# A change to a kernel

A Trainium2 kernel in raw Bass. Each change is traced through the code before it is run; then its result is given, and at the end why.

## The inputs

The reference program's inputs, by name, type and shape:

~~~text
x: float32 [2, 2048, 512]
cond_8: float32 [2, 8]
L0_cond_weight: float32 [8, 512, 512]
L0_cond_mask: float32 [512, 512]
L0_cond_bias: float32 [512]
L0_ffn_w_gate: float32 [2048, 512]
L0_ffn_w_up: float32 [2048, 512]
L0_ffn_w_down: float32 [512, 2048]
~~~

## The kernel

This version passes the check below. Parts that the changes do not touch are left out, as marked.

~~~python
from contextlib import ExitStack
import concourse.bass as bass
from concourse import mybir
F32 = mybir.dt.float32
BF16 = mybir.dt.bfloat16
F16 = mybir.dt.float16
ALU = mybir.AluOpType
ACT = mybir.ActivationFunctionType
AX = mybir.AxisListType
P = 128
BATCH, SEQ, HID, INNER, G = 2, 2048, 512, 2048, 8
TILES = BATCH * SEQ // P
HALF = TILES // BATCH
KH = HID // P
CH = INNER // 512
KI = INNER // P
PIECES = 4
T16 = P // G
BLOCKS = P // T16
EARLY = 6
FIRST = 3
XSLOTS = 8
LATE = TILES - 2
HSLOTS = 3
QSLOTS = 4
PLAIN = 8
SEEDED = 8
PAIR0 = SEEDED // 2
PAIR_END = LATE // 2
COND_C = 6
SUM_BANK = (7, 7, 7)
ROUND = 12582912.0
QMAX = 127.0
FLOOR = 1e-5
GATE, UP, MIX = 4, 0, 6
GA, GB, LAST = (4, 6, 0), (5, 7, 3), (6, 7, UP)
DOWN, UDOWN = 2, 3
PLAIN_BANK = GB[0], DOWN, LAST[0]
GFIRST = 3
GROUPS = HALF - GFIRST
GSTEP = 2 * GFIRST
USTEP = 10
UFIRST = (USTEP - GSTEP) // 2
LATE_SLICES = {(0, 1): (0, 0), (0, 2): (0, 1), (0, 3): (0, 2), (1, 0): (0, 3), (1, 1): (1, 0), (1, 2): (1, 1),
               (1, 3): (1, 2), (2, 0): (1, 3)}
PAIRS = HALF - 2
NB = HID // 2
def cond_bank(t):
    return t % 8 if t < PLAIN or t >= LATE else 2 * ((t // 2 - 7) % 3) + t % 2
def tiles_read(t):
    return t + 1 if t < PLAIN else PLAIN + t - LATE + 1
def apart(j):
    return isinstance(j, int) and j < UDOWN
def down_places(j):
    if apart(j):
        return (DOWN, slice(0, HID // 2)), (DOWN + 1, slice(0, HID // 2))
    return (DOWN, slice(0, HID // 2)), (DOWN, slice(HID // 2, HID))
def pair_banks(r):
    return cond_bank(2 * r), cond_bank(2 * r + 1)
KB = KI // 2
QBUF = 4
LOOP = range(3, 7)
def build(nc, xT, x, y_col, wcond, mask, bias, w_gate, w_up, w_down, out):
    with ExitStack() as ctx:
        def sb(name, shape, dt):
            return ctx.enter_context(nc.sbuf_tensor(name, shape, dt))
        def sem(name):
            return ctx.enter_context(nc.semaphore(name))
        tern_gate = sb("tern_gate", [P, CH, KH, 512], F16)
        tern_up = sb("tern_up", [P, CH, KH, 512], F16)
        tern_down = sb("tern_down", [P, KI, HID], F16)
        mask_sb = tern_down[:, :, :].rearrange("p a n -> p (a n)").bitcast(F32).rearrange("p (b k n) -> p b k n", b=BATCH, k=KH)
        w_bot = sb("w_bot", [P, BATCH, KH, HID], F32)
        qT = sb("qT", [P, TILES, KH, P], F16)
        xT_sb = sb("xT_sb", [P, XSLOTS, KH, P], F32)
        wc = sb("wc", [P, KH, BLOCKS, HID], F32)
        raw_a = wc[:, 0:2].rearrange("p k g n -> p (k g n)").rearrange("p (a n) -> p a n", a=PIECES)
        raw_b = wc[:, 2:4].rearrange("p k g n -> p (k g n)").rearrange("p (a n) -> p a n", a=PIECES)
        low = wc[:, 0:2].rearrange("p k g n -> p (k g n)")
        combo = low[:, 0:4096].bitcast(F16).rearrange("p (i k n) -> p i k n", i=4, k=KB)
        q2T = low[:, 4096:8192].bitcast(F16).rearrange("p (b k n) -> p b k n", b=QBUF, k=KI)
        area = wc[:, 2:4].rearrange("p k g n -> p (k g n)")
        prod = area[:, 0:4096].rearrange("p (b n) -> p b n", b=2)
        qsum = area[:, 4096:6144].bitcast(F16).rearrange("p (i k n) -> p i k n", i=4, k=KB)
        q2 = area[:, 6144:7168].bitcast(F16)
        silu = area[:, 7168:8192].rearrange("p (b n) -> p b n", b=2)
        post = w_bot[:, :].rearrange("p b k n -> p (b k n)")
        shared = post[:, 0:NB]
        gshared = post[:, 512:1536].rearrange("p (q n) -> p q n", q=2)
        gc22 = post[:, 1536:2560].rearrange("p (q n) -> p q n", q=2)
        gsum = post[:, 2560:3584].bitcast(F16).rearrange("p (b i k n) -> p b i k n", b=2, i=4, k=2)
        late = xT_sb[:, :].rearrange("p a k n -> p (a k n)")
        gsilu = late[:, 2048:4096].rearrange("p (q b n) -> p q b n", q=2, b=2)
        gcombo = [late[:, 0:2048].bitcast(F16).rearrange("p (i k n) -> p i k n", i=4, k=2), sb("gcombo", [P, 4, 2, 512], F16)]
        ucombo = ([area[:, 7168:8192].bitcast(F16).rearrange("p (i k n) -> p i k n", i=2, k=2)[:, i] for i in range(2)]
                  + [tern_gate[:, 2 + i, 0:2] for i in range(2)])
        ushared = post[:, 3584:4096]
        result = sb("result", [P, 2, HID], F32)
        bias_diff = sb("bias_diff", [P, NB], F32)
        x_res = sb("x_res", [P, 2, HID], F32)
        h_sb = sb("h_sb", [P, HSLOTS, HID], F32)
        q_sb = sb("q_sb", [P, QSLOTS, HID], F16)
        bias_sb = sb("bias_sb", [P, HID], F32)
        y_sb = sb("y_sb", [P, BATCH], F32)
        fold = sb("fold", [P, T16], F32)
        half_on = sb("half_on", [P, 2], F32)
        mix_w = sb("mix_w", [P, 3 * T16], F32)
        ident = sb("ident", [P, P], BF16)
        ones = sb("ones", [P, P], F32)
        abs_sum = sb("abs_sum", [P, 3, PIECES], F32)
        w_mean = sb("w_mean", [P, 4], F32)
        w_inv = sb("w_inv", [P, 4], F32)
        h_max = sb("h_max", [P, 8], F32)
        h_inv = sb("h_inv", [P, 8], F32)
        h_unit = sb("h_unit", [P, TILES], F32)
        gate_unit = sb("gate_unit", [P, TILES], F32)
        up_step = sb("up_step", [P, TILES], F32)
        out_unit = sb("out_unit", [P, TILES], F32)
        step_inv = sb("step_inv", [P, TILES], F32)
        p_floor = sb("p_floor", [P, TILES], F32)
        p_part = sb("p_part", [P, 2, 2], F32)
        p_max = sb("p_max", [P, 2], F32)
        p_inv = sb("p_inv", [P, 2], F32)
        p_scale = sb("p_scale", [P, 2], F32)
        warm = sb("warm", [P, 1], F32)
        cond_t0 = mask_sb[:, 0].rearrange("p k n -> p (k n)").rearrange("p (i k n) -> p i k n", i=4, k=2)
        shared0 = mask_sb[:, 1, 3].rearrange("p (b n) -> p b n", b=2)
        cond_t = gcombo[1].rearrange("p i k n -> p (i k n)").bitcast(F32).rearrange("p (i k n) -> p i k n", i=4, k=2)
        x_sum = [buf[:, :].rearrange("p b n -> p (b n)").rearrange("p (i k n) -> p i k n", i=4, k=2) for buf in (result, x_res)]
        cond_shared_sb = post[:, 0:512].rearrange("p (b n) -> p b n", b=2)
        x_tail = q_sb[:, :].rearrange("p a n -> p (a n)").bitcast(F32).rearrange("p (b n) -> p b n", b=2)
        ps = ctx.enter_context(nc.psum_tensor("ps", [P, 8, 512], F32))
        s_small = sem("s_small")
        s_bias = sem("s_bias")
        s_mask = [[sem(f"s_mask{b}_{k}") for k in range(KH)] for b in range(BATCH)]
        s_wc = [[sem(f"s_wc{k}_{i}") for i in range(4)] for k in range(KH)]
        s_raw = [[sem(f"s_raw{m}_{a}") for a in range(PIECES)] for m in range(3)]
        s_xT = [sem(f"s_xT{i}") for i in range(XSLOTS)]
        s_qT = [sem(f"s_qT{i}") for i in range(QSLOTS)]
        s_q2T = [sem(f"s_q2T{i}") for i in range(2)]
        s_xres = [sem(f"s_xres{i}") for i in range(2)]
        s_store = [sem(f"s_store{i}") for i in range(2)]
        ident_zero = sem("ident_zero")
        ident_ready = sem("ident_ready")
        fold_ready = sem("fold_ready")
        mix_w_ready = sem("mix_w_ready")
        half_ready = sem("half_ready")
        mix_psum = sem("mix_psum")
        half_copied = sem("half_copied")
        half_merged = sem("half_merged")
        w_bot0_ready = sem("w_bot0_ready")
        w_bot1_ready = sem("w_bot1_ready")
        abs_done = sem("abs_done")
        ones_ready = sem("ones_ready")
        abs_all_done = sem("abs_all_done")
        mean_step = sem("mean_step")
        scaled = sem("scaled")
        scaled_down = sem("scaled_down")
        clipped = sem("clipped")
        tern_done = sem("tern_done")
        cond_psum = sem("cond_psum")
        h_ready = sem("h_ready")
        h_col = sem("h_col")
        bias_diff_ready = sem("bias_diff_ready")
        cond_t_ready = [sem(f"cond_t_ready{b}") for b in range(BATCH)]
        x_sum_ready = sem("x_sum_ready")
        cond_seeded = sem("cond_seeded")
        cond_first = sem("cond_first")
        cond_copied = sem("cond_copied")
        cond_shared = sem("cond_shared")
        cond_shared_out = sem("cond_shared_out")
        cond_u2 = sem("cond_u2")
        cond_summed = sem("cond_summed")
        cond_u3 = sem("cond_u3")
        cond_c22 = sem("cond_c22")
        h_rounded = sem("h_rounded")
        q_ready = sem("q_ready")
        units_ready = sem("units_ready")
        gate_psum = sem("gate_psum")
        up_psum = sem("up_psum")
        silu_ready = sem("silu_ready")
        prod_ready = sem("prod_ready")
        part_ready = sem("part_ready")
        p_col = sem("p_col")
        p_rounded = sem("p_rounded")
        combo_ready = sem("combo_ready")
        sum_ready = sem("sum_ready")
        even_rounded = sem("even_rounded")
        sum3_ready = sem("sum3_ready")
        sum2_ready = sem("sum2_ready")
        ucombo_ready = sem("ucombo_ready")
        up_half_psum = sem("up_half_psum")
        gcombo_ready = [sem(f"gcombo_ready{q}") for q in range(2)]
        gsum_ready = sem("gsum_ready")
        group_psum = [sem(f"group_psum{q}") for q in range(3)]
        gshared_copied = [sem(f"gshared_copied{q}") for q in range(3)]
        gseed_copied = [sem(f"gseed_copied{q}") for q in range(3)]
        gseed_summed = [sem(f"gseed_summed{q}") for q in range(3)]
        gc22_done = [sem(f"gc22_done{q}") for q in range(3)]
        gsilu_ready = [sem(f"gsilu_ready{q}") for q in range(2)]
        shared_copied = sem("shared_copied")
        seed_copied = sem("seed_copied")
        c11_out = sem("c11_out")
        c12_out = sem("c12_out")
        c21_out = sem("c21_out")
        seed_summed = sem("seed_summed")
        c22_done = sem("c22_done")
        c22_scaled = sem("c22_scaled")
        unit_done = sem("unit_done")
        s_xtail = sem("s_xtail")
        s_last = sem("s_last")
        q2_ready = [sem(f"q2_ready{i}") for i in range(2)]
        down_psum = sem("down_psum")
        result_ready = sem("result_ready")
        plain_psum = sem("plain_psum")
        plain_scaled = sem("plain_scaled")
        last_ready = sem("last_ready")
        last_rounded = sem("last_rounded")
        tail_rounded = sem("tail_rounded")
        raws = [raw_a, raw_b, raw_a]
        abs_out = [tern_gate[:, :].rearrange("p c k n -> p c (k n)").bitcast(BF16),
                   tern_up[:, :].rearrange("p c k n -> p c (k n)").bitcast(BF16),
                   tern_down[:, :].rearrange("p (a k) n -> p a (k n)", a=PIECES).bitcast(BF16)]
        terns = [tern_gate[:, :].rearrange("p c k n -> p c (k n)"), tern_up[:, :].rearrange("p c k n -> p c (k n)"),
                 tern_down[:, :].rearrange("p (a k) n -> p a (k n)", a=PIECES)]
        def pair_shared(r):
            return shared0[:, r % 2] if 2 * r < HALF else cond_shared_sb[:, r % 2]
        block = ctx.enter_context(nc.Block())
        @block.sync
        def _(sp):
            def load_xT(t):
                if t >= XSLOTS:
                    sp.wait_ge(cond_psum, t - XSLOTS + 1)
                sp.dma_start(xT_sb[:, t % XSLOTS], xT[t]).then_inc(s_xT[t % XSLOTS], 16)
            def load_mask(b, k):
                sp.dma_start(mask_sb[:, b, k], mask[b, :, k]).then_inc(s_mask[b][k], 16)
            def load_wc(k):
                for i in range(4 if k > 0 else 0):
                    sp.dma_start(wc[:, k, 2 * i:2 * i + 2], wcond[k, :, 2 * i:2 * i + 2]).then_inc(s_wc[k][i], 16)
                load_mask(0, k)
            def load_raw(m, src, a):
                sp.dma_start(raws[m][:, a], src[a]).then_inc(s_raw[m][a], 16)
            def transpose_q(t):
                sp.wait_ge(q_ready, t + 1)
                sp.dma_start_transpose(qT[:, t], q_sb[:, t % QSLOTS]).then_inc(s_qT[t % QSLOTS], 16)
# ... lines 246 to 302 left out
            def transpose_q2(t):
                if t >= QBUF:
                    sp.wait_ge(down_psum, 7 * ((t - QBUF) // 2 + 1))
                for half in range(2):
                    sp.wait_ge(q2_ready[half], t + 1)
                    sp.dma_start_transpose(q2T[:, t % QBUF, KB * half:KB * half + KB, :],
                                           q2[:, 1024 * half:1024 * half + 1024]).then_inc(s_q2T[half], 16)
            def store(t):
                par = t % 2
                sp.wait_ge(result_ready, t + 1)
                sp.dma_start(out[t], result[:, par]).then_inc(s_store[par], 16)
                if t + 2 < LATE:
                    sp.dma_start(x_res[:, par], x[t + 2]).then_inc(s_xres[par], 16)
            for s in range(1, TILES):
                if s % 2 == 1 and s >= 5:
                    store(s - 5)
                    if s >= USTEP - 1:
                        transpose_q2(s - 1)
                    store(s - 4)
                if s % 2 == 0 or s < USTEP - 1:
                    transpose_q2(s - 1)
                if s in (2, 3):
# ... lines 325 to 327 left out
                        sp.wait_ge(s_qT[q], 16 * (TILES // QSLOTS))
                    for i in range(2):
                        sp.dma_start(x_tail[:, i], x[LATE + i]).then_inc(s_xtail, 16)
            transpose_q2(TILES - 1)
            store(LATE - 2)
            sp.wait_ge(last_ready, 1)
            sp.dma_start(out[LATE], h_sb[:, 0]).then_inc(s_last, 16)
            for half in range(2):
                cut = slice(NB * half, NB * half + NB)
                sp.wait_ge(last_ready, 2 + half)
                sp.dma_start(out[LATE + 1][:, cut], h_sb[:, 1, cut]).then_inc(s_last, 16)
            for par in range(2):
                sp.wait_ge(s_store[par], 16 * (LATE // 2))
            sp.wait_ge(s_last, 48)
        @block.gpsimd
        def _(pool):
            nc.gpsimd.memset(ident[:, :], 0.0).then_inc(ident_zero, 1)
            pool.wait_ge(ident_zero, 1)
            nc.gpsimd.affine_select(out=ident[:, :], in_=ident[:, :], compare_op=ALU.not_equal, fill=1.0, base=0,
                                    pattern=[[-1, P]], channel_multiplier=1).then_inc(ident_ready, 1)
            nc.gpsimd.memset(ones[:, :], 1.0).then_inc(ones_ready, 1)
            def combine_gate(q):
                combos, done = gcombo[q], gcombo_ready[q]
                pool.wait_ge(tern_done, PIECES)
                pool.wait_ge(cond_psum, LATE - 2 if q == 0 else LATE)
                for k in range(2):
                    b11, b12 = tern_gate[:, q, k], tern_gate[:, q + 2, k]
                    b21, b22 = tern_gate[:, q, 2 + k], tern_gate[:, q + 2, 2 + k]
                    nc.gpsimd.tensor_tensor(combos[:, 0, k], b12, b11, ALU.subtract).then_inc(done, 1)
                    nc.gpsimd.tensor_tensor(combos[:, 2, k], b22, b12, ALU.subtract).then_inc(done, 1)
                    pool.wait_ge(done, 4 * k + 1)
                    nc.gpsimd.tensor_tensor(combos[:, 1, k], b22, combos[:, 0, k], ALU.subtract).then_inc(done, 1)
                    pool.wait_ge(done, 4 * k + 3)
                    nc.gpsimd.tensor_tensor(combos[:, 3, k], b21, combos[:, 1, k], ALU.subtract).then_inc(done, 1)
            def combine_cond(b):
                b11, b12 = w_bot[:, b, 0:2, 0:NB], w_bot[:, b, 0:2, NB:HID]
                b21, b22 = w_bot[:, b, 2:4, 0:NB], w_bot[:, b, 2:4, NB:HID]
                combos, done = (cond_t0, cond_t)[b], cond_t_ready[b]
                pool.wait_ge((w_bot0_ready, w_bot1_ready)[b], KH)
                nc.gpsimd.tensor_tensor(combos[:, 0], b12, b11, ALU.subtract).then_inc(done, 1)
                nc.gpsimd.tensor_tensor(combos[:, 2], b22, b12, ALU.subtract).then_inc(done, 1)
                pool.wait_ge(done, 1)
                nc.gpsimd.tensor_tensor(combos[:, 1], b22, combos[:, 0], ALU.subtract).then_inc(done, 1)
                pool.wait_ge(done, 3)
                nc.gpsimd.tensor_tensor(combos[:, 3], b21, combos[:, 1], ALU.subtract).then_inc(done, 1)
            def apply_mask(k):
                pool.wait_ge(half_merged, 2 * k + 2)
                pool.wait_ge(s_mask[1][k], 16)
                nc.gpsimd.tensor_tensor(w_bot[:, 1, k], w_bot[:, 1, k], mask_sb[:, 1, k], ALU.mult).then_inc(w_bot1_ready, 1)
            def scale_piece(m, a):
                pool.wait_ge(mean_step, 3 * (m + 1))
                nc.gpsimd.tensor_scalar(raws[m][:, a], raws[m][:, a], w_inv[:, m:m + 1], ROUND, ALU.mult, ALU.add
                                        ).then_inc(scaled, 1)
            def pair_sum(r, i):
                s0, s1, n, sums = 2 * r % XSLOTS, 2 * r % XSLOTS + 1, r - PAIR0, x_sum[r % 2]
                a11, a12, a21, a22 = xT_sb[:, s0, 0:2], xT_sb[:, s0, 2:4], xT_sb[:, s1, 0:2], xT_sb[:, s1, 2:4]
                if i == 0:
                    for slot in (s0, s1):
                        pool.wait_ge(s_xT[slot], 16 * (2 * r // XSLOTS + 1))
                if n >= 2:
                    freed, count = ((cond_shared, n - 1), (cond_u2, n - 1), (cond_u3, n - 1), (cond_psum, 2 * r - 2))[i]
                    pool.wait_ge(freed, count)
                if i in (1, 3):
                    pool.wait_ge(x_sum_ready, 4 * n + (0, 1, 0, 2)[i])
                in0, in1, op = ((a21, a22, ALU.add), (sums[:, 0], a11, ALU.subtract), (a11, a21, ALU.subtract),
                                (a12, sums[:, 1], ALU.subtract))[i]
                nc.gpsimd.tensor_tensor(sums[:, i], in0, in1, op).then_inc(x_sum_ready, 1)
            def first_sums(r):
                pair_sum(r, 0)
                pair_sum(r, 1)
            def last_sums(r):
                pair_sum(r, 2)
                pair_sum(r, 3)
            combine_cond(0)
            for k in range(KH):
                apply_mask(k)
            first_sums(4)
            last_sums(4)
            first_sums(5)
            last_sums(5)
            combine_cond(1)
            first_sums(6)
            for a in range(PIECES):
                scale_piece(0, a)
                last_sums(6 + a)
                first_sums(7 + a)
            for a in range(PIECES):
                scale_piece(1, a)
                last_sums(10 + a)
                first_sums(11 + a)
            last_sums(14)
            b11, b12 = tern_down[:, 0:KB, 0:NB], tern_down[:, 0:KB, NB:HID]
            b21, b22 = tern_down[:, KB:KI, 0:NB], tern_down[:, KB:KI, NB:HID]
            pool.wait_ge(tern_done, 3 * PIECES)
            nc.gpsimd.tensor_tensor(combo[:, 0], b12, b11, ALU.subtract).then_inc(combo_ready, 1)
            nc.gpsimd.tensor_tensor(combo[:, 2], b22, b12, ALU.subtract).then_inc(combo_ready, 1)
            pool.wait_ge(combo_ready, 1)
            nc.gpsimd.tensor_tensor(combo[:, 1], b22, combo[:, 0], ALU.subtract).then_inc(combo_ready, 1)
            pool.wait_ge(combo_ready, 3)
            nc.gpsimd.tensor_tensor(combo[:, 3], b21, combo[:, 1], ALU.subtract).then_inc(combo_ready, 1)
            def unit_of(t):
                pool.wait_ge(p_col, 3 * t + 1)
                nc.gpsimd.tensor_scalar(out_unit[:, t:t + 1], p_max[:, t % 2:t % 2 + 1], up_step[:, t:t + 1], w_mean[:, 2:3],
                                        ALU.mult, ALU.mult).then_inc(unit_done, 1)
            def finish_first(j):
                pool.wait_ge(c11_out, j + 1)
                pool.wait_ge(c12_out, j + 1)
                pool.wait_ge(s_xres[0], 16 * j + 16)
                nc.gpsimd.tensor_tensor(result[:, 0], result[:, 0], x_res[:, 0], ALU.add).then_inc(result_ready, 1)
            def scale_c22(j):
                pool.wait_ge(c22_done, j + 1)
                nc.gpsimd.tensor_scalar(result[:, 1, NB:HID], result[:, 1, NB:HID], out_unit[:, 2 * j + 1:2 * j + 2], 1.0,
                                        ALU.mult, ALU.mult).then_inc(c22_scaled, 1)
            def finish_second(j):
                pool.wait_ge(c21_out, j + 1)
                pool.wait_ge(c22_scaled, j + 1)
                pool.wait_ge(s_xres[1], 16 * j + 16)
                nc.gpsimd.tensor_tensor(result[:, 1], result[:, 1], x_res[:, 1], ALU.add).then_inc(result_ready, 1)
            def finish_plain(i):
                pool.wait_ge(plain_scaled, i + 1)
                pool.wait_ge(s_xres[i], 16 * PAIRS + 16)
                nc.gpsimd.tensor_tensor(result[:, i], result[:, i], x_res[:, i], ALU.add).then_inc(result_ready, 1)
            def add_tiles(g, i):
                t0, t1, b = GSTEP + 2 * g, GSTEP + 2 * g + 1, g % 2
                a11, a12, a21, a22 = qT[:, t0, 0:2], qT[:, t0, 2:4], qT[:, t1, 0:2], qT[:, t1, 2:4]
                if i == 0:
                    if g == 0:
                        pool.wait_ge(cond_psum, TILES)
                        for q in range(QSLOTS):
                            pool.wait_ge(s_qT[q], 16 * ((LATE - 1 - q) // QSLOTS + 1))
                    if g == GROUPS - 1:
                        for q in range(QSLOTS):
                            pool.wait_ge(s_qT[q], 16 * (TILES // QSLOTS))
                    if g >= 2:
                        for q in range(2):
                            pool.wait_ge(group_psum[q], 7 * g - 7)
                    if g >= UFIRST + 2:
                        pool.wait_ge(group_psum[2], 7 * (g - UFIRST) - 7)
                if i in (1, 3):
                    pool.wait_ge(gsum_ready, 4 * g + (0, 1, 0, 2)[i])
                in0, in1, op = ((a21, a22, ALU.add), (gsum[:, b, 0], a11, ALU.subtract), (a11, a21, ALU.subtract),
                                (a12, gsum[:, b, 1], ALU.subtract))[i]
                nc.gpsimd.tensor_tensor(gsum[:, b, i], in0, in1, op).then_inc(gsum_ready, 1)
            def combine_up(k):
                b11, b12, b21, b22 = tern_up[:, 0, k], tern_up[:, 2, k], tern_up[:, 0, 2 + k], tern_up[:, 2, 2 + k]
                if k == 0:
                    pool.wait_ge(prod_ready, 4 * GSTEP)
                    pool.wait_ge(gate_psum, 4 * GSTEP)
                nc.gpsimd.tensor_tensor(ucombo[0][:, k], b12, b11, ALU.subtract).then_inc(ucombo_ready, 1)
                nc.gpsimd.tensor_tensor(ucombo[2][:, k], b22, b12, ALU.subtract).then_inc(ucombo_ready, 1)
                pool.wait_ge(ucombo_ready, 4 * k + 1)
                nc.gpsimd.tensor_tensor(ucombo[1][:, k], b22, ucombo[0][:, k], ALU.subtract).then_inc(ucombo_ready, 1)
                pool.wait_ge(ucombo_ready, 4 * k + 3)
                nc.gpsimd.tensor_tensor(ucombo[3][:, k], b21, ucombo[1][:, k], ALU.subtract).then_inc(ucombo_ready, 1)
            def third_sum(j):
                b0 = 2 * j % QBUF
                pool.wait_ge(sum_ready, 2 * j + 2)
                pool.wait_ge(down_psum, 7 * j - 2)
                nc.gpsimd.tensor_tensor(qsum[:, 3], q2T[:, b0, KB:KI], qsum[:, 1], ALU.subtract).then_inc(sum3_ready, 1)
            def second_sum(j):
                b0 = 2 * j % QBUF
                pool.wait_ge(down_psum, 7 * j - 1)
                nc.gpsimd.tensor_tensor(qsum[:, 2], q2T[:, b0, 0:KB], q2T[:, b0 + 1, 0:KB], ALU.subtract).then_inc(sum2_ready, 1)
            def round_half(t, half):
                pool.wait_ge(p_col, 3 * t + 3)
                cut = prod[:, 0, 1024 * half:1024 * half + 1024]
                nc.gpsimd.tensor_scalar(cut, cut, p_scale[:, 0:1], ROUND, ALU.mult, ALU.add).then_inc(even_rounded, 1)
            def convert_half(t, half):
                if t == LATE and half == 1:
                    pool.wait_ge(tail_rounded, 1)
                else:
                    pool.wait_ge(even_rounded, t - USTEP + 3 + half)
                pool.wait_ge(s_q2T[half], 16 * t)
                cut = slice(1024 * half, 1024 * half + 1024)
                nc.gpsimd.tensor_scalar(q2[:, cut], prod[:, 0, cut], -ROUND, 1.0, ALU.add, ALU.mult).then_inc(q2_ready[half], 1)
            for t in range(USTEP - 1):
                if t % 2 == 0:
                    if GSTEP - 2 <= t:
                        add_tiles((t - GSTEP + 2) // 2, 0)
                        add_tiles((t - GSTEP + 2) // 2, 1)
                    if t >= 4:
                        finish_first((t - 4) // 2)
                else:
                    if t >= 5:
                        scale_c22((t - 5) // 2)
                    if GSTEP - 1 <= t:
                        add_tiles((t - GSTEP + 1) // 2, 3)
                        add_tiles((t - GSTEP + 1) // 2, 2)
                    if t >= 5:
                        finish_second((t - 5) // 2)
                if t in (GSTEP, GSTEP + 1):
                    combine_up(t - GSTEP)
                unit_of(t)
                if t == 1:
                    combine_gate(1)
                if t == 2:
                    combine_gate(0)
            for t in range(USTEP - 1, TILES - 1, 2):
                for half in range(2):
                    round_half(t - 1, half)
                    convert_half(t - 1, half)
                scale_c22((t - 5) // 2)
                add_tiles((t - GSTEP + 1) // 2, 3)
                add_tiles((t - GSTEP + 1) // 2, 2)
                third_sum((t - 3) // 2)
                finish_second((t - 5) // 2)
                unit_of(t)
                second_sum((t - 3) // 2)
                if t + 1 < TILES - 2:
                    add_tiles((t - GSTEP + 3) // 2, 0)
                    add_tiles((t - GSTEP + 3) // 2, 1)
                finish_first((t - 3) // 2)
                if t + 1 < LATE:
                    unit_of(t + 1)
            round_half(LATE, 0)
            for half in range(2):
                convert_half(LATE, half)
            scale_c22(PAIRS - 1)
            finish_second(PAIRS - 1)
            unit_of(LATE)
            unit_of(TILES - 1)
            finish_plain(0)
            finish_plain(1)
        @block.scalar
        def _(act):
            def abs_sum_piece(m, a):
                act.wait_ge(s_raw[m][a], 16)
                if m == 2 and a == 0:
                    act.wait_ge(w_bot1_ready, KH)
                    act.wait_ge(cond_psum, HALF)
                nc.scalar.activation(abs_out[m][:, a], raws[m][:, a], ACT.Abs, accum_out=abs_sum[:, m, a:a + 1]
                                     ).then_inc(abs_done, 1)
            def cond_convert(t):
                slot, q = t % HSLOTS, t % QSLOTS
                if t >= QSLOTS:
                    act.wait_ge(s_qT[q], 16 * (t // QSLOTS))
                nc.scalar.activation(q_sb[:, q], h_sb[:, slot], ACT.Copy, bias=-ROUND).then_inc(q_ready, 1)
            def cond_round(t):
                slot = t % HSLOTS
                act.wait_ge(h_col, 3 * t + 3)
                nc.scalar.activation(h_sb[:, slot], h_sb[:, slot], ACT.Copy, bias=ROUND, scale=h_inv[:, slot:slot + 1]
                                     ).then_inc(h_rounded, 1)
                act.wait_ge(h_rounded, t + 1)
                cond_convert(t)
            def seed_bias(r):
                if r < PAIR0 + 3:
                    act.wait_ge(h_ready, 2 * r - 6)
                else:
                    act.wait_ge(h_rounded, 2 * r - 5)
                act.wait_ge(s_bias, 16)
                nc.scalar.activation(ps[:, pair_banks(r)[1], 0:NB], bias_sb[:, 0:NB], ACT.Copy).then_inc(cond_seeded, 1)
            def copy_first(r):
                b0, b1 = pair_banks(r)
                act.wait_ge(cond_first, r - PAIR0 + 1)
                if r >= PAIR0 + 3:
                    act.wait_ge(h_rounded, 2 * r - 4)
                nc.scalar.activation(ps[:, b0, 0:NB], ps[:, b1, 0:NB], ACT.Copy).then_inc(cond_copied, 1)
            def scale_down(a):
                act.wait_ge(mean_step, 9)
                nc.scalar.activation(raws[2][:, a], raws[2][:, a], ACT.Copy, bias=ROUND, scale=w_inv[:, 2:3]).then_inc(scaled_down, 1)
            def pair_round(r, i):
                t, c = 2 * r + i, 4 + 2 * (r % 2) + i
                act.wait_ge(h_col, 6 * r + 6)
                act.wait_ge(q_ready, t - HSLOTS + 1)
                nc.scalar.activation(h_sb[:, t % HSLOTS], ps[:, pair_banks(r)[i]], ACT.Copy, bias=ROUND, scale=h_inv[:, c:c + 1]
                                     ).then_inc(h_rounded, 1)
            def pair_convert(r):
                act.wait_ge(h_rounded, 2 * r + 2)
                cond_convert(2 * r)
                cond_convert(2 * r + 1)
            def unit_column(s):
                return gate_unit[:, s:s + 1]
            def silu_chunk(s, i):
                n = 4 * s + i
                act.wait_ge(gate_psum, n + 1)
                if s == 0 and i == 0:
                    act.wait_ge(units_ready, 4)
                if n >= 2:
                    act.wait_ge(prod_ready, n - 1)
                bank = (GATE, GATE + 1)[i % 2] if s < GSTEP - 1 else GB[i % 2]
                nc.scalar.activation(silu[:, n % 2], ps[:, bank], ACT.Silu, scale=unit_column(s)).then_inc(silu_ready, 1)
            def copy_gshared(g, q):
                act.wait_ge(group_psum[q], 7 * g + 1)
                if g > 0:
                    act.wait_ge(gc22_done[q], g)
                nc.scalar.activation(gshared[:, q], ps[:, GA[q]], ACT.Copy).then_inc(gshared_copied[q], 1)
            def copy_ushared(n):
                act.wait_ge(group_psum[2], 7 * n + 1)
                if n > 0:
                    act.wait_ge(gc22_done[2], n)
                nc.scalar.activation(ushared, ps[:, GA[2]], ACT.Copy).then_inc(gshared_copied[2], 1)
            def copy_useed(n):
                act.wait_ge(group_psum[2], 7 * n + 2)
                act.wait_ge(prod_ready, 4 * (USTEP + 2 * n - 1) + 3)
                nc.scalar.activation(ps[:, GB[2]], ps[:, GA[2]], ACT.Copy).then_inc(gseed_copied[2], 1)
            def copy_gseed(g, q):
                act.wait_ge(group_psum[q], 7 * g + 2)
                if g == 0:
                    act.wait_ge(silu_ready, 4 * GSTEP)
                nc.scalar.activation(ps[:, GB[q]], ps[:, GA[q]], ACT.Copy).then_inc(gseed_copied[q], 1)
            def silu_block(g, q, i):
                s = GSTEP + 2 * g
                if s + i // 2 == HALF:
                    act.wait_ge(units_ready, 8)
                if i < 3:
                    act.wait_ge(group_psum[q], 7 * g + (3, 6, 7)[i])
                else:
                    act.wait_ge(gc22_done[q], g + 1)
                if g > 0 or i >= 2:
                    act.wait_ge(prod_ready, 4 * s + q + (-3, -1, 1, 3)[i])
                source = (ps[:, GB[q]], ps[:, GB[q]], ps[:, GA[q]], gc22[:, q])[i]
                nc.scalar.activation(gsilu[:, q, i % 2], source, ACT.Silu, scale=unit_column(s + i // 2)
                                     ).then_inc(gsilu_ready[q], 1)
            def round_tile(t, par):
                act.wait_ge(p_col, 3 * t + 3)
                nc.scalar.activation(prod[:, par], prod[:, par], ACT.Copy, bias=ROUND, scale=p_scale[:, par:par + 1]
                                     ).then_inc(p_rounded, 1)
            def round_second_half(t):
                act.wait_ge(p_col, 3 * t + 3)
                cut = prod[:, 0, 1024:2048]
                nc.scalar.activation(cut, cut, ACT.Copy, bias=ROUND, scale=p_scale[:, 0:1]).then_inc(tail_rounded, 1)
            def convert(t, par, half):
                if t < TILES - 1:
                    act.wait_ge(p_rounded, t + 1 if t < USTEP - 2 else USTEP - 2 + (t - USTEP + 3) // 2)
                else:
                    act.wait_ge(last_rounded, half + 1)
                if t > 0:
                    act.wait_ge(s_q2T[half], 16 * t)
                nc.scalar.activation(q2[:, 1024 * half:1024 * half + 1024], prod[:, par, 1024 * half:1024 * half + 1024],
                                     ACT.Copy, bias=-ROUND).then_inc(q2_ready[half], 1)
            def copy_shared(j):
                act.wait_ge(down_psum, 7 * j + 1)
                if j > 0:
                    act.wait_ge(c22_done, j)
                bank, cut = down_places(j)[1]
                nc.scalar.activation(shared, ps[:, bank, cut], ACT.Copy).then_inc(shared_copied, 1)
            def copy_seed(j):
                act.wait_ge(down_psum, 7 * j + 2)
                act.wait_ge(shared_copied, j + 1)
                (abank, acut), (bank, cut) = down_places(j)
                nc.scalar.activation(ps[:, bank, cut], ps[:, abank, acut], ACT.Copy).then_inc(seed_copied, 1)
            def scale_c11(j):
                act.wait_ge(down_psum, 7 * j + (3 if apart(j) else 4))
                act.wait_ge(unit_done, 2 * j + 1)
                if j > 0:
                    act.wait_ge(s_store[0], 16 * j)
                bank, cut = down_places(j)[1]
                nc.scalar.activation(result[:, 0, 0:NB], ps[:, bank, cut], ACT.Copy, scale=out_unit[:, 2 * j:2 * j + 1]
                                     ).then_inc(c11_out, 1)
            def scale_c12(j):
                if apart(j):
                    act.wait_ge(down_psum, 7 * j + 5)
                else:
                    act.wait_ge(c22_done, j + 1)
                bank, cut = down_places(j)[1]
                nc.scalar.activation(result[:, 0, NB:HID], ps[:, bank, cut], ACT.Copy, scale=out_unit[:, 2 * j:2 * j + 1]
                                     ).then_inc(c12_out, 1)
            def scale_c21(j):
                act.wait_ge(down_psum, 7 * j + 7)
                act.wait_ge(unit_done, 2 * j + 2)
                if j > 0:
                    act.wait_ge(s_store[1], 16 * j)
                nc.scalar.activation(result[:, 1, 0:NB], ps[:, DOWN, 0:NB], ACT.Copy, scale=out_unit[:, 2 * j + 1:2 * j + 2]
                                     ).then_inc(c21_out, 1)
            def scale_plain(i):
                act.wait_ge(plain_psum, i + 1)
                act.wait_ge(unit_done, 2 * PAIRS + i + 1)
                act.wait_ge(s_store[i], 16 * PAIRS)
                nc.scalar.activation(result[:, i], ps[:, PLAIN_BANK[i]], ACT.Copy, scale=out_unit[:, 2 * PAIRS + i:2 * PAIRS + i + 1]
                                     ).then_inc(plain_scaled, 1)
            def odd_step(s):
                j = (s - 3) // 2 if s >= 3 else None
                g = (s - GSTEP) // 2 if s >= GSTEP else None
                nxt = (s + 1 - GSTEP) // 2 if GSTEP - 1 <= s < TILES - 1 else None
                if g is not None:
                    for i in (2, 3):
                        for q in range(2):
                            silu_block(g, q, i)
                else:
                    silu_chunk(s, 0)
                    silu_chunk(s, 1)
                if s >= 5:
# ... lines 710 to 783 left out
            def last_step():
                for q in range(2):
                    silu_block(GROUPS - 1, q, 2)
                silu_block(GROUPS - 1, 0, 3)
                scale_c21(PAIRS - 1)
                silu_block(GROUPS - 1, 1, 3)
                round_second_half(LATE)
            def even_half_step(s):
                j, g = (s - 4) // 2, (s - GSTEP) // 2
                for q in range(2):
                    silu_block(g, q, 0)
                round_tile(s - 1, 1)
                convert(s - 1, 1, 0)
                scale_c11(j)
                for q in range(2):
                    silu_block(g, q, 1)
                convert(s - 1, 1, 1)
                scale_c12(j)
# ... lines 802 to 848 left out
            scale_down(3)
            for s in range(0, USTEP, 2):
                even_step(s)
                if s + 1 < USTEP - 1:
                    odd_step(s + 1)
            for s in range(USTEP - 1, TILES - 2, 2):
                odd_half_step(s)
                even_half_step(s + 1)
# ... lines 857 to 864 left out
        def _(dve):
# ... lines 866 to 877 left out
            def merge_halves(k):
                for b in range(BATCH):
                    dve.wait_ge(mix_psum, 2 * k + 2)
                    dve.wait_ge(half_copied, 2 * k + b + 1)
                    nc.vector.scalar_tensor_tensor(out=w_bot[:, b, k], in0=ps[:, MIX + 1], scalar=half_on[:, 1 - b:2 - b],
                                                   in1=w_bot[:, b, k], op0=ALU.mult, op1=ALU.add).then_inc(half_merged, 1)
                    if b == 0:
                        apply_mask(k)
            def apply_mask(k):
                dve.wait_ge(half_merged, 2 * k + 1)
                dve.wait_ge(s_mask[0][k], 16)
                nc.vector.tensor_tensor(w_bot[:, 0, k], w_bot[:, 0, k], mask_sb[:, 0, k], ALU.mult).then_inc(w_bot0_ready, 1)
            def weight_mean(m):
                dve.wait_ge(abs_all_done, m + 1)
                nc.vector.tensor_reduce(w_mean[:, 3:4], ps[:, SUM_BANK[m], 0:PIECES], AX.X, ALU.add).then_inc(mean_step, 1)
                dve.wait_ge(mean_step, 3 * m + 1)
                nc.vector.tensor_scalar(w_mean[:, m:m + 1], w_mean[:, 3:4], 1.0 / (HID * INNER), FLOOR, ALU.mult, ALU.max
                                        ).then_inc(mean_step, 1)
                dve.wait_ge(mean_step, 3 * m + 2)
                nc.vector.reciprocal(w_inv[:, m:m + 1], w_mean[:, m:m + 1]).then_inc(mean_step, 1)
            def ternary_piece(m, a):
                n = PIECES * m + a
                if m < 2:
                    dve.wait_ge(scaled, n + 1)
                else:
                    dve.wait_ge(scaled_down, a + 1)
                nc.vector.tensor_scalar(terns[m][:, a], raws[m][:, a], -ROUND, 1.0, ALU.add, ALU.min).then_inc(clipped, 1)
                dve.wait_ge(clipped, n + 1)
                nc.vector.tensor_scalar(terns[m][:, a], terns[m][:, a], -1.0, None, ALU.max).then_inc(tern_done, 1)
# ... lines 907 to 920 left out
            def bias_difference():
                dve.wait_ge(s_bias, 16)
                nc.vector.tensor_tensor(bias_diff[:, :], bias_sb[:, NB:HID], bias_sb[:, 0:NB], ALU.subtract
                                        ).then_inc(bias_diff_ready, 1)
            def pair_share(r):
                dve.wait_ge(bias_diff_ready, 1)
                if r == PAIR0:
                    dve.wait_ge(w_bot1_ready, KH)
                dve.wait_ge(cond_shared, r - PAIR0 + 1)
                nc.vector.tensor_tensor(pair_shared(r), ps[:, COND_C, 0:NB], bias_diff[:, :], ALU.add
                                        ).then_inc(cond_shared_out, 1)
            def pair_seed(r):
                b0, b1 = pair_banks(r)
                dve.wait_ge(cond_u2, r - PAIR0 + 1)
                dve.wait_ge(cond_shared_out, r - PAIR0 + 1)
                nc.vector.tensor_tensor(ps[:, b0, NB:HID], ps[:, b1, 0:NB], pair_shared(r), ALU.add).then_inc(cond_summed, 1)
            def pair_c22(r):
                b1 = pair_banks(r)[1]
                dve.wait_ge(cond_u3, r - PAIR0 + 1)
                dve.wait_ge(cond_shared_out, r - PAIR0 + 1)
                nc.vector.tensor_tensor(ps[:, b1, NB:HID], ps[:, b1, 0:NB], pair_shared(r), ALU.add).then_inc(cond_c22, 1)
# ... lines 942 to 971 left out
            def column(tensor, s):
                return tensor[:, s:s + 1] if isinstance(s, int) else tensor[:, bass.ds(s, 1)]
# ... lines 974 to 988 left out
            def sum_seed(j):
                dve.wait_ge(down_psum, 7 * j + 4)
                dve.wait_ge(shared_copied, j + 1)
                dve.wait_ge(c11_out, j + 1)
                bank, cut = down_places(j)[1]
                nc.vector.tensor_tensor(ps[:, bank, cut], ps[:, DOWN, 0:NB], shared, ALU.add).then_inc(seed_summed, 1)
            def sum_c22(j):
                first = isinstance(j, int) and j == 0
                dve.wait_ge(down_psum, 7 * j + 6)
                if not first:
                    dve.wait_ge(s_store[1], 16 * j)
                nc.vector.tensor_tensor(result[:, 1, NB:HID], ps[:, DOWN, 0:NB], shared, ALU.add).then_inc(c22_done, 1)
            def finish_last(i, c=None):
                lo, hi = (0, HID) if c is None else (NB * c, NB * c + NB)
                bank = LAST[0] if c is None else LAST[1 + c]
                dve.wait_ge(plain_psum, 3 if c is None else 4 + c)
                dve.wait_ge(s_xtail, 32)
                dve.wait_ge(unit_done, TILES)
                nc.vector.scalar_tensor_tensor(out=h_sb[:, i, lo:hi], in0=ps[:, bank, 0:hi - lo], scalar=column(out_unit, LATE + i),
                                               in1=x_tail[:, i, lo:hi], op0=ALU.mult, op1=ALU.add).then_inc(last_ready, 1)
            def product(s, par, i, g=None, n=None):
# ... lines 1010 to 1012 left out
                else:
                    dve.wait_ge(gsilu_ready[i % 2], 4 * g + 2 * par + i // 2 + 1)
                    source = gsilu[:, i % 2, i // 2]
                up = ps[:, GB[2] if isinstance(s, int) and s == USTEP - 1 and i == 2 else UP + i % 2]
                if n is None:
                    dve.wait_ge(up_psum, 4 * s + i + 1)
                elif i % 2 == 1:
                    dve.wait_ge(up_half_psum, 2 * s + i // 2 + 1 - 2 * USTEP)
                    if isinstance(s, int) and s == TILES - 1 and i == 3:
                        up = ps[:, GB[1]]
# ... lines 1023 to 1032 left out
            def sum_gseed(g, q):
                dve.wait_ge(group_psum[q], 7 * g + 4)
                dve.wait_ge(gshared_copied[q], g + 1)
                dve.wait_ge(gsilu_ready[q], 4 * g + 1)
                nc.vector.tensor_tensor(ps[:, GB[q]], ps[:, GA[q]], gshared[:, q], ALU.add).then_inc(gseed_summed[q], 1)
            def sum_gc22(g, q):
                first = isinstance(g, int) and g == 0
                dve.wait_ge(group_psum[q], 7 * g + 5)
                if not first:
                    dve.wait_ge(gsilu_ready[q], 4 * g)
                nc.vector.tensor_tensor(gc22[:, q], ps[:, GA[q]], gshared[:, q], ALU.add).then_inc(gc22_done[q], 1)
            def sum_useed(n):
                dve.wait_ge(group_psum[2], 7 * n + 4)
                dve.wait_ge(gshared_copied[2], n + 1)
                dve.wait_ge(prod_ready, 8 * n + 4 * USTEP + 1)
                nc.vector.tensor_tensor(ps[:, GB[2]], ps[:, GA[2]], ushared, ALU.add).then_inc(gseed_summed[2], 1)
            def sum_uc22(n):
                dve.wait_ge(group_psum[2], 7 * n + 5)
                dve.wait_ge(prod_ready, 8 * n + 4 * USTEP + 3)
                nc.vector.tensor_tensor(ps[:, GB[2]], ps[:, GA[2]], ushared, ALU.add).then_inc(gc22_done[2], 1)
            def largest_of_all(s, par):
                dve.wait_ge(prod_ready, 4 * s + 4)
                nc.vector.tensor_reduce(p_part[:, par, 0:1], prod[:, par], AX.X, ALU.max, apply_absolute_value=True
                                        ).then_inc(part_ready, 2)
            def largest(s, par, i, lo, hi):
                dve.wait_ge(prod_ready, 4 * s + hi)
                nc.vector.tensor_reduce(p_part[:, par, i:i + 1], prod[:, par, 512 * lo:512 * hi], AX.X, ALU.max,
                                        apply_absolute_value=True).then_inc(part_ready, 1)
            def step(s, par, late=None, j=None, b0=0, g=None):
# ... lines 1062 to 1076 left out
                if j is not None and par == 1:
                    add_blocks(j, 1, b0, b1)
                    if not (isinstance(s, int) and s == USTEP - 1):
                        add_blocks(j, 3, b0, b1)
                if j is not None and par == 0:
# ... lines 1082 to 1131 left out
            def find_scale(s, par, two=True):
                if not (isinstance(s, int) and s < 2):
                    dve.wait_ge(unit_done, s - 1)
                dve.wait_ge(part_ready, 2 * s + 2)
                nc.vector.tensor_scalar(p_max[:, par:par + 1], p_part[:, par, 0:1], p_part[:, par, 1:2] if two else column(p_floor, s),
                                        column(p_floor, s), ALU.max, ALU.max).then_inc(p_col, 1)
                dve.wait_ge(p_col, 3 * s + 1)
                nc.vector.reciprocal(p_inv[:, par:par + 1], p_max[:, par:par + 1]).then_inc(p_col, 1)
                dve.wait_ge(p_col, 3 * s + 2)
                nc.vector.tensor_scalar(p_scale[:, par:par + 1], p_inv[:, par:par + 1], QMAX, None, ALU.mult
                                        ).then_inc(p_col, 1)
            def round_last():
                dve.wait_ge(p_col, 3 * TILES)
                for half in range(2):
                    cut = prod[:, 1, 1024 * half:1024 * half + 1024]
                    nc.vector.tensor_scalar(cut, cut, p_scale[:, 1:2], ROUND, ALU.mult, ALU.add).then_inc(last_rounded, 1)
# ... lines 1148 to 1185 left out
            step(3, 1, j=0, b0=0)
            for s in range(4, USTEP):
                step(s, s % 2, j=(s - 4 + s % 2) // 2, b0=(s - 4 + s % 2) % QBUF,
                     g=(s - GSTEP) // 2 if s >= GSTEP else None)
                if s < 8:
                    unit_step(1, s - 4)
                if s == 7:
                    dve.wait_ge(units_ready, 8)
            for s in range(USTEP, 4 * LOOP[0]):
                half_step(s, s % 2, (s - 4 + s % 2) // 2, (s - 4 + s % 2) % QBUF, (s - GSTEP) // 2, (s - USTEP) // 2)
            for u in LOOP:
                half_step(4 * u, 0, 2 * u - 2, 0, 2 * u - GFIRST, 2 * u - USTEP // 2)
                half_step(4 * u + 1, 1, 2 * u - 1, 2, 2 * u - GFIRST, 2 * u - USTEP // 2)
                half_step(4 * u + 2, 0, 2 * u - 1, 2, 2 * u + 1 - GFIRST, 2 * u + 1 - USTEP // 2)
                half_step(4 * u + 3, 1, 2 * u, 0, 2 * u + 1 - GFIRST, 2 * u + 1 - USTEP // 2)
            for s in range(4 * LOOP[-1] + 4, TILES):
                half_step(s, s % 2, (s - 4 + s % 2) // 2, (s - 4 + s % 2) % QBUF, (s - GSTEP) // 2, (s - USTEP) // 2)
            round_last()
            finish_last(0)
# ... lines 1205 to 1207 left out
        def _(pe):
            def cond_products(t, ks):
                for k in ks:
                    ins = nc.tensor.matmul(ps[:, cond_bank(t)], xT_sb[:, t % XSLOTS, k], w_bot[:, t // HALF, k],
                                           start=(k == 0), stop=(k == KH - 1))
                    if k == KH - 1:
                        ins.then_inc(cond_psum, 1)
            def mix_products(k):
                if k > 0:
                    pe.wait_ge(half_copied, 2 * k)
                    pe.wait_ge(half_merged, 2 * k)
                for half in range(2):
                    for c in range(4):
                        if half == 0:
                            pe.wait_ge(s_wc[k][c], 16)
                        ins = nc.tensor.matmul(ps[32 * c:32 * c + 32, MIX + half], mix_w[:, T16 * half:T16 * half + 32],
                                               wc[:, k, 2 * c + half], start=True, stop=True)
                    ins.then_inc(mix_psum, 1)
            def early_products(k, tiles):
                pe.wait_ge(w_bot0_ready, k + 1)
                for t in tiles:
                    if k == 0:
                        pe.wait_ge(s_xT[t], 16)
                    cond_products(t, [k])
            def tile_of(t, k):
                return qT[:, t, k] if isinstance(t, int) else qT[:, bass.ds(t, 1), k].rearrange("p a n -> p (a n)")
# ... lines 1234 to 1246 left out
            def up_chunk(s, i):
                if not (isinstance(s, int) and s == 0 and i < 2):
                    pe.wait_ge(prod_ready, 4 * s + i - 1)
                bank = UP + i % 2
                if isinstance(s, int) and s == USTEP - 1 and i == 2:
                    bank = GB[2]
                    pe.wait_ge(c12_out, UDOWN)
                for k in range(KH):
                    ins = nc.tensor.matmul(ps[:, bank], tile_of(s, k), tern_up[:, i, k], start=(k == 0), stop=(k == KH - 1))
                ins.then_inc(up_psum, 1)
            def half_chunk(s, i):
                final = isinstance(s, int) and s == TILES - 1 and i == 3
                if final:
                    pe.wait_ge(gsilu_ready[1], 4 * GROUPS - 2)
                else:
                    pe.wait_ge(prod_ready, 4 * s + i - 1)
                for k in range(KH):
                    ins = nc.tensor.matmul(ps[:, GB[1] if final else UP + 1], tile_of(s, k), tern_up[:, i, k], start=(k == 0), stop=(k == KH - 1))
                ins.then_inc(up_half_psum, 1)
            def chunk(s, i):
                gate_chunk(s, i)
                up_chunk(s, i)
# ... lines 1269 to 1359 left out
            def down_cut(t, half, c):
                pe.wait_ge(s_q2T[half], 16 * t + 16)
                if half == 0 and c == 0:
                    pe.wait_ge(prod_ready, 4 * TILES)
                for k in range(KB * half, KB * half + KB):
                    ins = nc.tensor.matmul(ps[:, LAST[1 + c], 0:NB], q2T[:, t % QBUF, k],
                                           tern_down[:, k, NB * c:NB * c + NB], start=(k == 0), stop=(k == KI - 1))
                if half == 1:
                    ins.then_inc(plain_psum, 1)
# ... lines 1369 to 1376 left out
            def abs_total(m):
                if m == 0:
                    pe.wait_ge(ones_ready, 1)
                pe.wait_ge(h_ready, PLAIN)
                pe.wait_ge(abs_done, PIECES * (m + 1))
                if m > 0:
                    pe.wait_ge(mean_step, 3 * m - 2)
                nc.tensor.matmul(ps[:, SUM_BANK[m], 0:PIECES], ones[:, :], abs_sum[:, m], start=True, stop=True
                                 ).then_inc(abs_all_done, 1)
# ... lines 1386 to 1484 left out
            def step(s, odd, j, b0, g, gb):
                first = isinstance(j, int) and j == 0
                for i in range(CH):
# ... lines 1488 to 1499 left out
                    if odd:
# ... lines 1501 to 1504 left out
                        if i >= 1 and g is not None:
                            for q in range(3 if isinstance(s, int) and s == USTEP - 1 else 2):
                                group_product(g + 1, q, i - 1, s + 1, 1 - gb)
                    else:
# ... lines 1509 to 1543 left out
            step(3, 1, 0, 0, None, 0)
            for s in range(4, USTEP):
                g = (s - GSTEP) // 2
                step(s, s % 2, (s - 4 + s % 2) // 2, (s - 4 + s % 2) % QBUF, g if s >= GSTEP - 1 else None, g % 2)
            for s in range(USTEP, 4 * LOOP[0]):
                g = (s - GSTEP) // 2
                (even_half_step, odd_half_step)[s % 2](s, (s - 4 + s % 2) // 2, (s - 4 + s % 2) % QBUF, g, g % 2)
# ... lines 1551 to 1567 left out
def kernel(x, cond_8, L0_cond_weight, L0_cond_mask, L0_cond_bias, L0_ffn_w_gate, L0_ffn_w_up, L0_ffn_w_down):
# ... lines 1569 to 1571 left out
    def a(v):
        return np.ascontiguousarray(v)
# ... lines 1574 to 1591 left out
    aps = {n: nc.dram_tensor(n, v.shape, mybir.dt.from_np(v.dtype), kind="ExternalInput").ap() for n, v in arrays.items()}
    out = nc.dram_tensor("out", (TILES, P, HID), F32, kind="ExternalOutput").ap()
# ... lines 1594 to 1597 left out
~~~

## The check

Each version is built for the chip and then run in the instruction-level simulator with its race detector on. The run must end, and the outputs must be finite and agree with the reference within bounds. A version can fail by a data race, a semaphore race, a deadlock, NaN or inf, wrong values, a read of memory that it has not written, or a refusal by the build. The simulator fills memory that was never written with NaN and refuses most reads of bytes that still belong to an earlier tile. The race detector takes semaphore waits and drains, with what follows from them, as order. Queue order serves between TensorE's matmuls and transposes, except in the row-tile case below; on another engine it does not order a compute instruction's write after an earlier compute instruction's read, whatever the distance. It also counts as data races, when nothing orders them, two engines on one PSUM bank and 32-partition quadrant, reads included; two matmuls from different row tiles of one tiling mode into one bank and quadrant; and two Pool instructions in which different Q7 cores both read or both write the same 16 partitions, the cores being counted from each operand's start partition. A wait on an engine's compute instruction covers its earlier compute instructions. Most reads of SBUF or PSUM bytes last written under another tensor's name are refused, padding included.

## Change 1, to the kernel above

~~~diff
--- before.py
+++ after.py
@@ -34,12 +34,12 @@
 FLOOR = 1e-5
 GATE, UP, MIX = 4, 0, 6
 GA, GB, LAST = (4, 6, 0), (5, 7, 3), (6, 7, UP)
-DOWN, UDOWN = 2, 3
+DOWN, UDOWN = 2, 2
 PLAIN_BANK = GB[0], DOWN, LAST[0]
 GFIRST = 3
 GROUPS = HALF - GFIRST
 GSTEP = 2 * GFIRST
-USTEP = 10
+USTEP = 8
 UFIRST = (USTEP - GSTEP) // 2
 LATE_SLICES = {(0, 1): (0, 0), (0, 2): (0, 1), (0, 3): (0, 2), (1, 0): (0, 3), (1, 1): (1, 0), (1, 2): (1, 1),
                (1, 3): (1, 2), (2, 0): (1, 3)}
@@ -515,8 +515,9 @@
                         add_tiles((t - GSTEP + 1) // 2, 2)
                     if t >= 5:
                         finish_second((t - 5) // 2)
-                if t in (GSTEP, GSTEP + 1):
-                    combine_up(t - GSTEP)
+                if t == GSTEP:
+                    combine_up(0)
+                    combine_up(1)
                 unit_of(t)
                 if t == 1:
                     combine_gate(1)
~~~

### Trace

1. Hunks in order.
   - `DOWN, UDOWN = 2, 2`: changes `apart`, hence `down_places`, the waits in `scale_c11`/`scale_c12`, and the `c12_out` wait in `up_chunk`; PSUM banks 2 and 3.
   - `USTEP = 8`: UFIRST becomes 1. It moves the border between full and half steps on all engines, touching GB[2]=3, GA[2]=0, `even_rounded`, `p_rounded`, `up_half_psum`, `group_psum[2]`.
   - `if t == GSTEP:` runs `combine_up(0)` and `combine_up(1)` at t=6; writes `ucombo`, counts `ucombo_ready`.

2. Do the two constants agree? Pair j is the `j` of steps 2j+3 and 2j+4, from `j = (s - 4 + s % 2) // 2`. With USTEP=8, step 7 has j=2, the first pair that is not `apart`. Pairs 0 and 1 end their use of bank 3 by step 6. The old values gave j=3 at step 9 with UDOWN=3, so the relation holds.

3. Is bank 3 free when the up path takes it? `up_chunk(7, 2)` selects GB[2] and waits `c12_out, UDOWN`, value 2. Pair 1 uses bank 3 for seeds, c11 and c12; `scale_c12(1)` waits `down_psum` 12, and `sum_c22` reads only DOWN. `c12_out`=2 therefore follows the last printed access of bank 3. `copy_useed(0)` then waits `prod_ready` 4*7+3=31, which is product (7,2), the reader of bank 3.

4. Would pair 2 deadlock in one shared bank? `scale_c12(2)` waits `c22_done` 3. `sum_c22(2)` waits `down_psum` 20 and `s_store[1]` 32. That store count is store(1) and store(3); store(3) is issued at SP s=7 and needs `finish_second(1)`, at Pool t=7. Pool gets there after `third_sum(2)`, which needs `sum_ready` 6 and `down_psum` 12. Nothing printed in that chain asks for pair 2's c22.

5. Pool coverage. The first loop is now t=0..6: `finish_first` j=0,1, `scale_c22`/`finish_second` j=0, `unit_of` 0..6. The second loop starts at t=7 with rounding of tile 6, `scale_c22(1)`, `third_sum(2)`, `finish_second(1)`, `unit_of(7)`, `finish_first(2)`, `unit_of(8)`. It ends at t=29. No index is skipped or doubled. DVE's `add_blocks(j, 3, ...)` is skipped at s=7, exactly where `third_sum(2)` takes over.

6. Rounding counters. `convert_half(6, half)` waits `even_rounded` 1+half; tile 8 waits 3+half. Tile 30 half 0 waits 25: twelve earlier even tiles give 24, plus `round_half(LATE, 0)`. On ScalarE, p_rounded has six values from tiles 0..5; tile 7 waits 6+(7-8+3)//2=7, tile 9 waits 8. These agree.

7. `combine_up(1)` moved earlier: do its destinations still have readers? The `prod_ready` 24 and `gate_psum` 24 waits cover six tiles, so the silu buffers and the gate chunks of tiles 0..5 are finished. The tern_gate destination is the b12 part; `combine_gate` read it earlier, and its wait `done` 7 at k=1 covers those reads. For k=1 the waits are `ucombo_ready` 5 and 7, after four increments from k=0. That closes both operands. All starts are partition 0, and GpSimd touches SBUF only.

8. Could the added work at t=6 block Pool? `prod_ready` 24 and `gate_psum` 24 belong to tile 5, and k=1 waits only on its own chain. `unit_of(6)` afterwards needs p_col 19. `find_scale(6)` asks `unit_done` 5, already given at t=4. No circle appears.

9. Group three's buffers. `add_tiles(3, 0)` waits `group_psum[2]` 7*(3-1)-7=7, the finish of n=0, which is g=1 and the previous user of gsum half 1. `sum_useed(0)` waits `prod_ready` 33, product (8,0). DVE's half steps start with n=0, and the loop's `2 * u - USTEP // 2` gives n=2 at s=12, as (12-8)/2.

10. DVE units: `unit_step(1, s - 4)` runs at s=4..7, all still inside range(4, 8), and the `units_ready` 8 wait at s==7 remains.

11. SP at s=7: store(2), transpose_q2(6), store(3). Store(2) needs `finish_first(1)` at Pool t=6. The transpose needs `down_psum` 14 and Pool's conversion of tile 6; neither needs store(3). ScalarE runs even steps 0..6, odd steps 1..5, then half steps from 7.

12. Left out: bodies of `half_step`, `odd_half_step`, `even_step`, `group_product` and the rolled PE loop, so a fixed constant there cannot be excluded. The Trainium skill's PSUM page requires care when groups share a bank and quadrant, since a first matmul clears the whole bank's bits; pair 2 enters the `down_places` form that later pairs already take.

13. Forecast: the constants move together and every printed counter agrees. The riskiest new access is bank 3 at step 7, closed by `pe.wait_ge(c12_out, UDOWN)`. A pass is expected.

Verdict before the run: it passes the check (chance of passing: 82 in 100).

### Result

The version passed the check.

## Why change 1 passed

A near version deadlocked:

~~~text
DeadlockException: Deadlock detected!
simulate(): machine quiescent with 15 timeline(s) still parked — deadlock:
  Core 0: ACT waits for PE, PE waits for ACT.
  Core 0: ACT is stuck at I-1682 (EventSemaphore, just before kernel.py:664): down_psum (Sem240) is 14 and must be >= 15. PE I-5048 (Matmult, kernel.py:1343) would add 1, but comes 12 instructions after I-5034, where PE is stuck; 83 more instructions would add to it.
  Core 0: PE is stuck at I-5034 (Matmult, kernel.py:1256): c12_out (Sem230) is 2 and must be >= 3. ACT I-1719 (Activation, kernel.py:684) would add 1, but comes 23 instructions after I-1682, where ACT is stuck; 11 more instructions would add to it.
[cut]
~~~

From that version to this one:

~~~diff
--- before.py
+++ after.py
@@ -35,5 +35,5 @@
 GATE, UP, MIX = 4, 0, 6
 GA, GB, LAST = (4, 6, 0), (5, 7, 3), (6, 7, UP)
-DOWN, UDOWN = 2, 3
+DOWN, UDOWN = 2, 2
 PLAIN_BANK = GB[0], DOWN, LAST[0]
 GFIRST = 3
~~~

The likeliest break was at step 7, the new `USTEP - 1`. There `up_chunk(7, 2)` moves to `GB[2]`, bank 3, after `pe.wait_ge(c12_out, UDOWN)`. The pairs for which `apart` is true also use bank 3.

Pair j is the `j` of steps 2j+3 and 2j+4, so pair 1's use of bank 3 ends at step 6 and pair 2 starts at step 7. With `UDOWN = 2`, the wait asks for the c12 of pairs 0 and 1, whose products PE issued earlier. Pair 2 stays in bank 2 through `down_places`.

The near version kept `UDOWN = 3` with the other lines the same. Its message shows PE stuck with c12_out at 2, needing 3. The missing increment is `scale_c12(2)` on ACT. ACT was held at down_psum 14, needing 15, which is the `7 * j + 1` of `copy_shared(2)`. The matmul that would add it comes 12 instructions behind PE's own stuck one. PE waited for a pair that it had not yet issued.

The rule comes from the code and the message: an in-order queue must not wait on a result that needs a later instruction of that same queue. The simulator pass does not show how the chip would run.

The trace in hindsight. Step 3 decided it, together with step 2: "`c12_out`=2 therefore follows the last printed access of bank 3" and pair 1's use of bank 3 ends at step 6. A recount gives the same values: `down_psum` 12 for `scale_c12(1)`, `prod_ready` 31, `even_rounded` 25 and `p_rounded` 7 and 8. Step 4 looked for a deadlock through the stores. The near version's circle is a different one, PE's own wait on pair 2, which steps 2 and 3 exclude without naming it. Steps 4, 8 and 11 rest partly on unprinted step bodies, as step 12 admits. The result settles step 12's doubt about a fixed constant there, for the simulator.

To carry over. When the step at which a PSUM bank changes owner moves, recount which pair is in flight at that step. Check that the wait guarding the bank counts only pairs whose matmuls PE has already issued.
